# A change to a kernel

A Trainium2 kernel in Tile for eight cores. Each change is traced through the code before it is run; then its result is given, and at the end why.

## The inputs

From the reference program:

~~~python
kernel_name = 'mk_sandwich_d1_jaxref_r2_48c96b'
~~~

The reference program's inputs, by name, type and shape, before any split over the cores:

~~~text
L0_attn_r: bfloat16 [8, 2048, 512]
L0_attn_B_re: bfloat16 [64]
L0_attn_B_im: bfloat16 [64]
L0_attn_C_re: bfloat16 [512, 64]
L0_attn_C_im: bfloat16 [512, 64]
L0_attn_P_re: bfloat16 [64]
L0_attn_P_im: bfloat16 [64]
L0_attn_Q_re: bfloat16 [64]
L0_attn_Q_im: bfloat16 [64]
L0_attn_diag_re: bfloat16 [64]
L0_attn_diag_im: bfloat16 [64]
L0_attn_step: bfloat16 [1]
L0_attn_D: bfloat16 [1]
L0_ffn_wf: bfloat16 [512, 512]
L0_ffn_uf: bfloat16 [512, 512]
L0_ffn_bf: bfloat16 [512]
L0_ffn_wi: bfloat16 [512, 512]
L0_ffn_ui: bfloat16 [512, 512]
L0_ffn_bi: bfloat16 [512]
L0_ffn_wc: bfloat16 [512, 512]
L0_ffn_uc: bfloat16 [512, 512]
L0_ffn_bc: bfloat16 [512]
L0_ffn_wo: bfloat16 [512, 512]
L0_ffn_uo: bfloat16 [512, 512]
L0_ffn_bo: bfloat16 [512]
L0_ffn_in_c: bfloat16 [512]
~~~

## The kernel

This version passes the check below.

~~~python
import numpy as np
import ml_dtypes
import concourse.tile as tile
import concourse.bass as bass
from concourse import mybir
from concourse.libnrt import PhysicalAddress, get_dma_mask_from_physical, logical_to_physical_core_id
BF = mybir.dt.bfloat16
F32 = mybir.dt.float32
I32 = mybir.dt.int32
ALU = mybir.AluOpType
ACT = mybir.ActivationFunctionType
AX = mybir.AxisListType
ET = mybir.EngineType
G8 = [list(range(8))]
SEQ = 2048
EPS = 1e-5
CORES = ("core_a", "core_b", "hbm")
def input_shard_spec():
    s = {"L0_attn_C_re": (CORES, None), "L0_attn_C_im": (CORES, None)}
    return s
def _consts(nc):
    n = 64
    eye = np.eye(128, dtype=np.float32)
    jm = np.zeros((128, 128), np.float32)
    for i in range(n):
        jm[i, n + i] = -1.0
        jm[n + i, i] = 1.0
    sgn = np.ones((128, 1), np.float32)
    sgn[n:] = -1.0
    c32 = np.concatenate([eye, jm, sgn], axis=1)
    w = 2.0 * np.pi * np.arange(SEQ) / SEQ
    tab = np.stack([np.cos(w / 2), np.sin(w / 2)], axis=1).astype(np.float32)
    tab[SEQ // 2, 0] = 0.0
    return (
        nc.inline_tensor(c32, name="c32"),
        nc.inline_tensor(eye.astype(ml_dtypes.bfloat16), name="eyeb"),
        nc.inline_tensor(tab, name="ftab"),
    )
def raw(i):
    return getattr(i, "ins", i)
def _rows(t, off, n, parts=128):
    return bass.AP(tensor=t, offset=off, ap=[[0, parts], [1, n]])
def kernel(tc, ins, outs):
    nc = tc.nc
    V, S, P, T = nc.vector, nc.scalar, nc.gpsimd, nc.tensor
    x = ins["L0_attn_r"]
    out = outs[0]
    c32d, eyebd, ftabd = _consts(nc)
    kd = nc.dram_tensor("kd", [159, 64], BF)
    pa_ = lambda k: ins["L0_attn_" + k]
    pf_ = lambda k: ins["L0_ffn_" + k]
    def tt(o, a, b, op, e=None):
        return (e or V).tensor_tensor(o, a, b, op)
    def rsqrt(pool, var, n, tag, e=None):
        e = e or V
        xh = pool.tile([128, n], F32, name="xh" + tag)
        y = pool.tile([128, n], F32, name="ry" + tag)
        t = pool.tile([128, n], F32, name="rt" + tag)
        e.tensor_scalar(xh[:], var, EPS, 0.5, ALU.add, ALU.mult)
        e.tensor_scalar(y[:].bitcast(I32), xh[:].bitcast(I32), -0.5, float(0x5F3759DF - 0x00400000), ALU.mult, ALU.add)
        for _ in range(2):
            if n == 1 and e is V:
                V.scalar_tensor_tensor(t[:], y[:], xh[:], y[:], ALU.mult, ALU.mult)
            else:
                tt(t[:], y[:], y[:], ALU.mult, e)
                tt(t[:], t[:], xh[:], ALU.mult, e)
            e.tensor_scalar(t[:], t[:], -1.0, 1.5, ALU.mult, ALU.add)
            tt(y[:], y[:], t[:], ALU.mult, e)
        return y
    from contextlib import ExitStack
    with ExitStack() as st:
        keep = st.enter_context(tc.sbuf_pool(name="keep", bufs=1))
        tmp = st.enter_context(tc.sbuf_pool(name="tmp", bufs=2))
        psA = st.enter_context(tc.psum_pool(name="psA", bufs=6))
        psB = st.enter_context(tc.psum_pool(name="psB", bufs=2))
        def bank(dt=F32, pool=None, name="big"):
            return (pool or psA).tile([128, 512 if dt == F32 else 1024], dt, name=name)
        xb = [keep.tile([128, 8, 512], BF, name=f"xb{k}") for k in range(2)]
        gr = [keep.tile([128, 8, 8, 64], BF, name=f"gr{k}") for k in range(2)]
        usa = keep.tile([128, 2, 8, 8, 64], BF, name="usa")
        us = [usa[:, k] for k in range(2)]
        zT = [keep.tile([128, 8, 4, 128], BF, name="zT0"), None]
        wall = keep.tile([128, 8, 4, 512], BF, name="wall")
        eyeb = keep.tile([128, 128], BF, name="eyeb_s")
        b16 = keep.tile([128, 16], F32, name="b16")
        bias0 = keep.tile([128, 12], F32, name="bias0")
        c0b = keep.tile([128, 4], BF, name="c0b")
        bor = keep.tile([1, 512], BF, name="bor")
        one = keep.tile([1, 128], BF, name="one")
        par_cm = tc.sbuf_pool(name="par", bufs=1)
        par = par_cm.__enter__()
        cv_cm = tc.sbuf_pool(name="cv", bufs=1)
        cv = cv_cm.__enter__()
        ur = cv.tile([128, 16, 8, 64], BF, name="ur")
        TT = cv.tile([128, 128, 64], BF, name="TT")
        QQ = cv.tile([128, 128, 64], BF, name="QQ")
        SS = cv.tile([128, 16, 8, 64], BF, name="SS")
        prow = par.tile([128, 8, 64], BF, name="prow")
        stp = par.tile([128, 2], BF, name="stp")
        ft = par.tile([128, 2, 2], F32, name="ft")
        c32 = par.tile([128, 257], F32, name="c32_s")
        crow = par.tile([64, 128], BF, name="crow")
        wn = ("wf", "wi", "wc", "wo", "uf", "ui", "uc", "uo")
        wst = gr[1][:, 0:4].rearrange("p t b h -> p t (b h)")
        nc.sync.dma_start(out=stp[:, 0:1], in_=_rows(pa_("step"), 0, 1))
        S.dma_start(out=prow[:, 0], in_=_rows(pa_("diag_re"), 0, 64))
        S.dma_start(out=prow[:, 1], in_=_rows(pa_("diag_im"), 0, 64))
        P.dma_start(out=prow[:, 4], in_=_rows(pa_("P_re"), 0, 64))
        P.dma_start(out=prow[:, 5], in_=_rows(pa_("P_im"), 0, 64))
        nc.sync.dma_start(out=prow[:, 2], in_=_rows(pa_("Q_re"), 0, 64))
        last_sp = nc.sync.dma_start(out=prow[:, 3], in_=_rows(pa_("Q_im"), 0, 64))
        P.dma_start(out=c32[:], in_=c32d[:, :])
        P.dma_start(out=eyeb[:], in_=eyebd[:, :])
        P.dma_start(out=prow[:, 6], in_=_rows(pa_("B_re"), 0, 64))
        P.dma_start(out=prow[:, 7], in_=_rows(pa_("B_im"), 0, 64))
        P.dma_start(out=crow[:, 0:64], in_=pa_("C_re")[:, :])
        P.dma_start(out=crow[:, 64:128], in_=pa_("C_im")[:, :])
        P.dma_start(out=stp[:, 1:2], in_=_rows(pa_("D"), 0, 1))
        with tc.issue_after(raw(last_sp)):
            for arm in tc.SwitchCoreId([ET.SP], n=128):
                r = arm.logical % 8
                def xload(k, b0):
                    for b in range(b0, b0 + 4):
                        nc.sync.dma_start(out=xb[k][:, b], in_=bass.AP(
                            tensor=x, offset=(b * 2048 + k * 1024 + r * 128 + 63) * 512,
                            ap=[[64 * 512, 2], [-512, 64], [1, 512]]))
                xload(0, 0)
                nc.sync.dma_start(out=ft[:], in_=ftabd[256 * r:256 * r + 256, :].rearrange("(j p) c -> p j c", p=128))
                nc.sync.dma_start(out=wst, in_=pf_(wn[r])[:, :].rearrange("(j p) c -> p j c", p=128))
                xload(0, 4)
                xload(1, 0)
                xload(1, 4)
        N = 64
        _n = [0]
        def scr(shape):
            return tmp.tile([128] + shape, F32, name="scr%d" % int(np.prod(shape)))
        def ptile(shape, dt=F32):
            _n[0] += 1
            return par.tile([128] + shape, dt, name=f"pp{_n[0]}")
        ht = ptile([1]); nht = ptile([1])
        V.tensor_scalar(ht[:], stp[:, 0:1], 1e-6, 0.5, ALU.max, ALU.mult)
        V.tensor_scalar(nht[:], ht[:], -1.0, None, ALU.mult)
        P3 = ptile([3, N]); Q3 = ptile([3, N])
        V.tensor_copy(Q3[:, 1:3], prow[:, 2:4])
        V.tensor_scalar(Q3[:, 0], prow[:, 3], -1.0, None, ALU.mult)
        V.tensor_copy(P3[:, 1:3], prow[:, 4:6])
        V.tensor_scalar(P3[:, 0], prow[:, 5], -1.0, None, ALU.mult)
        B2 = ptile([2, N]); V.tensor_copy(B2[:], prow[:, 6:8])
        B3n = ptile([N]); V.tensor_scalar(B3n[:], prow[:, 7], -1.0, None, ALU.mult)
        eye = c32[:, 0:128]; jm = c32[:, 128:256]; sgn = c32[:, 256:257]
        bc = lambda ap, k: ap.unsqueeze(1).to_broadcast([128, k, N])
        def cmul(o, ar, ai, b3, e=None):
            t = scr([2, N])
            tt(o, bc(ar, 2), b3[:, 1:3], ALU.mult, e)
            tt(t[:], bc(ai, 2), b3[:, 0:2], ALU.mult, e)
            tt(o, o, t[:], ALU.add, e)
        hl = ptile([2, N])
        V.tensor_scalar(hl[:], prow[:, 0:2], ht[:], None, ALU.mult)
        omr = ptile([N]); V.tensor_scalar(omr[:], hl[:, 0], -1.0, 1.0, ALU.mult, ALU.add)
        dd = ptile([2, N])
        s1 = ptile([N]); s2 = scr([N])
        tt(s1[:], omr[:], omr[:], ALU.mult); tt(s2[:], hl[:, 1], hl[:, 1], ALU.mult)
        tt(s1[:], s1[:], s2[:], ALU.add); V.reciprocal(s1[:], s1[:])
        tt(dd[:, 0], omr[:], s1[:], ALU.mult); tt(dd[:, 1], hl[:, 1], s1[:], ALU.mult)
        dP = ptile([3, N]); dQ = ptile([3, N])
        cmul(dP[:, 1:3], dd[:, 0], dd[:, 1], P3)
        V.tensor_scalar(dP[:, 0], dP[:, 2], -1.0, None, ALU.mult)
        cmul(dQ[:, 1:3], dd[:, 0], dd[:, 1], Q3, P)
        dQc = ptile([3, N])
        P.tensor_copy(dQc[:, 0], dQ[:, 2]); P.tensor_copy(dQc[:, 1], dQ[:, 1])
        P.tensor_scalar(dQc[:, 2], dQ[:, 2], -1.0, None, ALU.mult)
        qd = ptile([2, N]); cmul(qd[:], Q3[:, 1], Q3[:, 2], dP)
        sq = ptile([2]); V.tensor_reduce(sq[:], qd[:], AX.X, ALU.add)
        V.tensor_scalar(sq[:], sq[:], ht[:], None, ALU.mult)
        V.tensor_scalar(sq[:, 0:1], sq[:, 0:1], 1.0, None, ALU.add)
        sq2 = ptile([2]); tt(sq2[:], sq[:], sq[:], ALU.mult)
        sm = ptile([1]); tt(sm[:], sq2[:, 0:1], sq2[:, 1:2], ALU.add); V.reciprocal(sm[:], sm[:])
        kap = ptile([2])
        V.tensor_scalar(sm[:], sm[:], ht[:], None, ALU.mult)
        V.tensor_scalar(kap[:, 0:1], sq[:, 0:1], sm[:], -2.0, ALU.mult, ALU.mult)
        V.tensor_scalar(kap[:, 1:2], sq[:, 1:2], sm[:], 2.0, ALU.mult, ALU.mult)
        kP = ptile([3, N]); kt_ = ptile([2, N])
        V.tensor_scalar(kt_[:], dP[:, 0:2], kap[:, 1:2], None, ALU.mult)
        V.scalar_tensor_tensor(kP[:, 1:3], dP[:, 1:3], kap[:, 0:1], kt_[:], ALU.mult, ALU.add)
        V.tensor_scalar(kP[:, 0], kP[:, 2], -1.0, None, ALU.mult)
        d2 = ptile([2, N])
        P.tensor_scalar(d2[:, 0], dd[:, 0], 2.0, -1.0, ALU.mult, ALU.add)
        P.tensor_scalar(d2[:, 1], dd[:, 1], 2.0, None, ALU.mult)
        v2 = lambda ap: ap.rearrange("p (a n) -> p a n", a=2)
        di_ = scr([128]); dj_ = scr([128]); dA = ptile([128]); dAT = ptile([128])
        tt(v2(di_[:]), v2(eye), bc(d2[:, 0], 2), ALU.mult, P)
        tt(v2(dj_[:]), v2(jm), bc(d2[:, 1], 2), ALU.mult, P)
        tt(dA[:], di_[:], dj_[:], ALU.add, P)
        tt(dAT[:], di_[:], dj_[:], ALU.subtract, P)
        row = lambda t, a: t[0:1, a:a + 2].rearrange("p a n -> p (a n)")
        pA = bank(name="aux", pool=psB)
        T.matmul(pA[:, 0:128], row(kP, 1), row(dQc, 1), start=True, stop=False)
        T.matmul(pA[:, 0:128], row(kP, 0), row(dQc, 0), start=False, stop=True)
        T.matmul(pA[:, 128:256], row(dQc, 1), row(kP, 1), start=True, stop=False)
        T.matmul(pA[:, 128:256], row(dQc, 0), row(kP, 0), start=False, stop=True)
        def lnx(k, na):
            mv = tmp.tile([128, 8, 2], F32, name="mvx")
            sa = tmp.tile([128, 8, 2], F32, name="sax")
            for b in range(na):
                jk = gr[0][:, b].rearrange("p b h -> p (b h)")
                S.activation(jk, xb[k][:, b], ACT.Identity, accum_out=sa[:, b, 0:1])
                jk = gr[0][:, b].rearrange("p b h -> p (b h)")
                S.activation(jk, xb[k][:, b], ACT.Square, accum_out=sa[:, b, 1:2])
            for b in range(na, 8):
                bs = tmp.tile([128, 6], F32, name="bs")
                V.bn_stats(bs[:], xb[k][:, b])
                V.bn_aggr(mv[:, b], bs[:])
            if na:
                V.tensor_scalar(mv[:, 0:na], sa[:, 0:na], 1.0 / 512, None, ALU.mult)
                m2 = tmp.tile([128, 8], F32, name="m2x")
                tt(m2[:, 0:na], mv[:, 0:na, 0], mv[:, 0:na, 0], ALU.mult)
                tt(mv[:, 0:na, 1], mv[:, 0:na, 1], m2[:, 0:na], ALU.subtract)
            rs = rsqrt(tmp, mv[:, :, 1], 8, "x")
            nm = tmp.tile([128, 8], F32, name="nmx")
            V.scalar_tensor_tensor(nm[:], mv[:, :, 0], -1.0, rs[:], ALU.mult, ALU.mult)
            for b in range(8):
                o = us[k][:, :, b, :]
                i_ = xb[k][:, b].rearrange("p (s h) -> p s h", s=8)
                if b < na:
                    S.activation(o, i_, ACT.Identity, scale=rs[:, b:b + 1], bias=nm[:, b:b + 1])
                else:
                    V.tensor_scalar(o, i_, mv[:, b, 0:1], rs[:, b:b + 1], ALU.subtract, ALU.mult)
        def a2a_u(k):
            with tc.collective(replica_groups=G8, shared_outs=[ur[:]], sems=1, stream=f"u{k}") as cc:
                o = ur[:, 8 * k:8 * k + 8].rearrange("p r b h -> p r (b h)")
                inc = cc.remote_dma_broadcast_einops(
                    o, us[k].rearrange("p s b h -> p s (b h)"), remote_sem=cc.sems[0],
                    rearrange="R p S f -> S p R f")
                cc.wait_inc(cc.sems[0], inc, acquire=[ur[:, 8 * k:8 * k + 8]])
        wsd = gr[1][:, 4:8].rearrange("p t b h -> p t (b h)")
        bst = par.tile([16, 128], BF, name="bst")
        for i, k in enumerate(("bf", "bi", "bc", "in_c")):
            P.dma_start(out=bst[4 * i:4 * i + 4, :], in_=pf_(k)[:].rearrange("(a p) -> a p", p=128))
        P.dma_start(out=bor[:], in_=bass.AP(tensor=pf_("bo"), offset=0, ap=[[512, 1], [1, 512]]))
        def wpiece(kt, eng):
            pt = bank(BF)
            for j in range(4):
                T.transpose(pt[:, j * 128:j * 128 + 128], wst[:, j, kt * 128:kt * 128 + 128], eyeb[:])
            eng(wsd[:, kt], pt[:, 0:512])
            with tc.collective(replica_groups=G8, shared_outs=[wall[:, :, kt]], sems=1, stream=f"w{kt}") as cc:
                inc = cc.remote_dma_broadcast_einops(
                    wall[:, :, kt], wsd[:, kt], remote_sem=cc.sems[0], repeat="R p f -> S p R f")
                cc.wait_inc(cc.sems[0], inc, acquire=[wall[:, :, kt]])
        AP_ = {}
        AA = ptile([2, 128])
        tt(AA[:, 0], pA[:, 0:128], dA[:], ALU.add)
        tt(AA[:, 1], pA[:, 128:256], dAT[:], ALU.add)
        A1T = AA[:, 1]
        AP_[1] = (AA[:, 0], AA[:, 1])
        m = 1
        while m < 128:
            a, aT = AP_[m]
            pq = bank(name="aux", pool=psB)
            T.matmul(pq[:, 0:128], aT, a, start=True, stop=True)
            T.matmul(pq[:, 128:256], a, aT, start=True, stop=True)
            n2 = ptile([2, 128])
            V.tensor_copy(n2[:].rearrange("p a n -> p (a n)"), pq[:, 0:256])
            AP_[2 * m] = (n2[:, 0], n2[:, 1])
            m *= 2
        ncs = ptile([2]); V.tensor_scalar(ncs[:], ft[:, :, 0], -1.0, None, ALU.mult)
        EE = ptile([2, 2, N])
        for j in range(2):
            V.tensor_scalar(EE[:, j, 0], hl[:, 0], ncs[:, j:j + 1], None, ALU.mult)
            V.tensor_scalar(EE[:, j, 1], hl[:, 1], ncs[:, j:j + 1], ft[:, j, 1:2], ALU.mult, ALU.add)
        E2 = scr([2, 2, N]); tt(E2[:], EE[:], EE[:], ALU.mult)
        rm = ptile([2, N]); tt(rm[:], E2[:, :, 0], E2[:, :, 1], ALU.add)
        V.reciprocal(rm[:], rm[:])
        V3 = ptile([2, 3, N])
        tt(V3[:, :, 1], EE[:, :, 0], rm[:], ALU.mult)
        tt(V3[:, :, 0], EE[:, :, 1], rm[:], ALU.mult)
        V.tensor_scalar(V3[:, :, 2], V3[:, :, 0], -1.0, None, ALU.mult)
        QX = ptile([2, 2, N])
        B3 = ptile([3, N])
        V.tensor_copy(B3[:, 1:3], B2[:]); V.tensor_copy(B3[:, 0], B3n[:])
        cmul(QX[:, 0], Q3[:, 1], Q3[:, 2], B3)
        cmul(QX[:, 1], Q3[:, 1], Q3[:, 2], P3)
        kk = ptile([2, 2, 2])
        for j in range(2):
            t1 = scr([2, 2, N]); t2 = scr([2, 2, N])
            for c in range(2):
                tt(t1[:, c], bc(QX[:, c, 0], 2), V3[:, j, 1:3], ALU.mult)
                tt(t2[:, c], bc(QX[:, c, 1], 2), V3[:, j, 0:2], ALU.mult)
            tt(t1[:], t1[:], t2[:], ALU.add)
            V.tensor_reduce(kk[:, j], t1[:], AX.X, ALU.add)
        hc = ptile([2]); V.tensor_scalar(hc[:], ft[:, :, 0], ht[:], None, ALU.mult)
        for j in range(2):
            V.tensor_scalar(kk[:, j], kk[:, j], hc[:, j:j + 1], None, ALU.mult)
        V.tensor_scalar(kk[:, :, 1, 0], kk[:, :, 1, 0], 1.0, None, ALU.add)
        D2 = ptile([2, 2]); tt(D2[:], kk[:, :, 1], kk[:, :, 1], ALU.mult)
        dr = ptile([2]); tt(dr[:], D2[:, :, 0], D2[:, :, 1], ALU.add); V.reciprocal(dr[:], dr[:])
        q = ptile([2, 2])
        a1 = ptile([2, 2]); a2 = ptile([2, 2])
        tt(a1[:], kk[:, :, 0], kk[:, :, 1], ALU.mult)
        tt(q[:, :, 0], a1[:, :, 0], a1[:, :, 1], ALU.add)
        tt(a2[:, :, 0], kk[:, :, 0, 1], kk[:, :, 1, 0], ALU.mult)
        tt(a2[:, :, 1], kk[:, :, 0, 0], kk[:, :, 1, 1], ALU.mult)
        tt(q[:, :, 1], a2[:, :, 0], a2[:, :, 1], ALU.subtract)
        tt(q[:], q[:], dr[:].unsqueeze(2).to_broadcast([128, 2, 2]), ALU.mult)
        R1 = ptile([2, 2]); R2 = ptile([2, 2])
        V.tensor_scalar(R1[:, :, 0], ft[:, :, 0], ht[:], 1.0 / SEQ, ALU.mult, ALU.mult)
        V.tensor_scalar(R2[:, :, 0], ft[:, :, 1], ht[:], 1.0 / SEQ, ALU.mult, ALU.mult)
        m1 = ptile([2, 4])
        tt(m1[:, :, 0], R1[:, :, 0], q[:, :, 0], ALU.mult)
        tt(m1[:, :, 1], R2[:, :, 0], q[:, :, 1], ALU.mult)
        tt(m1[:, :, 2], R1[:, :, 0], q[:, :, 1], ALU.mult)
        tt(m1[:, :, 3], R2[:, :, 0], q[:, :, 0], ALU.mult)
        tt(R1[:, :, 1], m1[:, :, 0], m1[:, :, 1], ALU.subtract)
        tt(R2[:, :, 1], m1[:, :, 2], m1[:, :, 3], ALU.add)
        pab = bank(name="aux", pool=psB)
        for j in range(2):
            T.matmul(pab[:, 0:2], V3[:, j, 1:3].rearrange("p a n -> p (a n)"), R1[:, j], start=j == 0, stop=False)
            T.matmul(pab[:, 0:2], V3[:, j, 0:2].rearrange("p a n -> p (a n)"), R2[:, j], start=False, stop=j == 1)
        ab = ptile([2]); ab8 = ptile([8, 2])
        V.tensor_copy(ab[:], pab[:, 0:2])
        MB = ptile([128]); MP = ptile([128]); mt1 = scr([128]); mt2 = scr([128])
        tt(v2(mt1[:]), v2(eye), bc(B2[:, 0], 2), ALU.mult, P)
        tt(v2(mt2[:]), v2(jm), bc(B2[:, 1], 2), ALU.mult, P)
        tt(MB[:], mt1[:], mt2[:], ALU.subtract, P)
        mt3 = scr([128]); mt4 = scr([128])
        tt(v2(mt3[:]), v2(eye), bc(P3[:, 1], 2), ALU.mult, P)
        tt(v2(mt4[:]), v2(jm), bc(P3[:, 2], 2), ALU.mult, P)
        tt(MP[:], mt4[:], mt3[:], ALU.subtract, P)
        wpiece(0, S.copy)
        wpiece(1, S.copy)
        with tc.collective(replica_groups=G8, shared_outs=[ab8[:]], sems=1, stream="ab") as cc:
            inc = cc.remote_dma_broadcast_einops(ab8[:], ab[:], remote_sem=cc.sems[0], repeat="R p f -> S p R f")
            cc.wait_inc(cc.sems[0], inc, acquire=[ab8[:]])
        A128T = ptile([128], BF)
        V.tensor_copy(A128T[:], AP_[128][1])
        Ab = {}
        for m in (16, 32, 64):
            Ab[m] = ptile([128], BF)
            V.tensor_copy(Ab[m][:], AP_[m][0])
        z7 = ptile([64], BF)
        P.memset(z7[0:31], 0.0)
        nc.sync.dma_start(out=kd[0:31, :], in_=z7[0:31])
        Drow = ptile([64]); e0 = ptile([128])
        P.memset(e0[0:1], 0.0); P.memset(e0[0:1, 0:1], 1.0)
        V.tensor_copy(Drow[:], stp[:, 1:2].to_broadcast([128, 64]))
        P.memset(TT[0:32, 0:32], 0.0)
        P.memset(TT[64:128, 0:64], 0.0)
        P.memset(TT[64:96, 64:96], 0.0)
        P.memset(SS[:, 0], 0.0)
        P.memset(one[:], 1.0)
        pc = bank(BF, name="aux", pool=psB)
        T.transpose(pc[:, 0:64], crow[:], eyeb[0:64, 0:64])
        Ctf = ptile([64])
        V.tensor_scalar(Ctf[:], pc[:, 0:64], sgn, None, ALU.mult)
        lnx(0, 8)
        a2a_u(0)
        lnx(1, 0)
        a2a_u(1)
        pt = bank(BF)
        T.transpose(pt[:, 0:16], bst[:], eyeb[0:16, 0:16])
        V.tensor_copy(b16[:], pt[:, 0:16])
        V.tensor_copy(c0b[:], pt[:, 12:16])
        abr = ptile([2])
        V.tensor_reduce(abr[:], ab8[:].rearrange("p r c -> p c r"), AX.X, ALU.add)
        pX = bank(name="aux", pool=psB)
        T.matmul(pX[:, 0:1], MB[:], abr[:, 0:1], start=True, stop=False)
        T.matmul(pX[:, 0:1], MP[:], abr[:, 1:2], start=False, stop=True)
        GG = ptile([128])
        V.tensor_copy(GG[:, 0:1], pX[:, 0:1])
        m = 1
        while m < 128:
            pg = bank(name="aux", pool=psB)
            T.matmul(pg[:, 0:m], AP_[m][1], GG[:, 0:m], start=True, stop=True)
            V.tensor_copy(GG[:, m:2 * m], pg[:, 0:m])
            m *= 2
        pk = bank(name="aux", pool=psB)
        T.matmul(pk[:, 0:64], GG[:], Ctf[:], start=True, stop=False)
        T.matmul(pk[:, 0:64], e0[0:1, :], Drow[0:1, :], start=False, stop=True)
        kT = ptile([64], BF)
        V.tensor_copy(kT[:], pk[:, 0:64])
        nc.sync.dma_start(out=kd[31:159, :], in_=kT[:])
        tl = [None, None]
        for j, (q0, q1, p0, p1) in enumerate(((0, 64, 32, 128), (32, 64, 0, 32), (96, 128, 64, 96), (64, 128, 96, 128))):
            eng = S if j % 2 else nc.sync
            tl[j % 2] = eng.dma_start(out=TT[q0:q1, p0:p1].rearrange("p a h -> p (a h)"),
                          in_=bass.AP(tensor=kd, offset=0, ap=[[64, q1 - q0], [1, (p1 - p0) * 64]]))
        Gp = ptile([2, 64])
        V.tensor_copy(Gp[:], GG[:].rearrange("p (a b) -> p a b", b=64)[:, ::-1, :])
        pw = bank(name="aux", pool=psB)
        T.matmul(pw[:, 0:128], Gp[:].rearrange("p a b -> p (a b)"), A1T, start=True, stop=True)
        W = ptile([128], BF)
        V.tensor_copy(W[:], pw[:, 0:128])
        Qf = ptile([16, 64])
        V.tensor_copy(Qf[:, 0], Ctf[:])
        m = 1
        while m < 16:
            pq = bank()
            T.matmul(pq[:, 0:64 * m], AP_[m][0], Qf[:, 0:m].rearrange("p a h -> p (a h)"), start=True, stop=True)
            S.copy(Qf[:, m:2 * m].rearrange("p a h -> p (a h)"), pq[:, 0:64 * m])
            m *= 2
        V.tensor_copy(QQ[:, 0:16], Qf[:])
        m = 16
        ev = 0
        while m < 128:
            for c in range(0, m, 8):
                pq = bank()
                T.matmul(pq[:], Ab[m][:], QQ[:, c:c + 8].rearrange("p a h -> p (a h)"), start=True, stop=True)
                o = QQ[:, m + c:m + c + 8].rearrange("p a h -> p (a h)")
                (S.copy if ev % 2 else V.tensor_copy)(o, pq[:])
                ev += 1
            m *= 2
        wpiece(2, S.copy)
        with tc.issue_after(raw(tl[1])):
            wpiece(3, S.copy)
        with tc.issue_after(raw(tl[0])):
          for arm in tc.SwitchCoreId([ET.SP], n=128):
              r = arm.logical % 8
              for k in range(2):
                nc.sync.dma_start(out=xb[k][:], in_=x[:, k * 1024 + r * 128:k * 1024 + r * 128 + 128, :].rearrange("b p h -> p b h"))
        lhs = lambda w, kt, mt: wall[:, w, kt, mt * 128:mt * 128 + 128]
        rhsw = lambda w, kt: wall[:, w, kt, :]
        gs = us
        for i in range(15):
            uu = ur[:, i].rearrange("p b h -> p (b h)")
            for hf in range(2):
                cs = slice(256 * hf, 256 * hf + 256)
                ps = bank()
                T.matmul(ps[:, 0:256], W[:], uu[:, cs], start=True, stop=i == 0)
                if i > 0:
                    T.matmul(ps[:, 0:256], A128T[:], SS[:, i].rearrange("p b h -> p (b h)")[:, cs], start=False, stop=True)
                (S.copy if hf else V.tensor_copy)(SS[:, i + 1].rearrange("p b h -> p (b h)")[:, cs], ps[:, 0:256])
        for hb in range(16):
            py = bank()
            pv = py[:].rearrange("p (h i b) -> p h i b", h=4, i=16)
            for hh in range(4):
                h = hb * 4 + hh
                T.matmul(pv[:, hh], TT[:, :, h], ur[:, :, :, h], start=True, stop=False)
                T.matmul(pv[:, hh], QQ[:, :, h], SS[:, :, :, h], start=False, stop=True)
            S.activation(usa[:, :, :, :, hb * 4:hb * 4 + 4].rearrange("p k i b h -> p h (k i b)"),
                         py[:].rearrange("p (h c) -> p h c", h=4), ACT.Gelu)
        for k in range(2):
            with tc.collective(replica_groups=G8, shared_outs=[gr[k][:]], sems=1, stream=f"g{k}") as cc:
                inc = cc.remote_dma_broadcast_einops(
                    gr[k][:].rearrange("p r b h -> p r (b h)"), us[k].rearrange("p s b h -> p s (b h)"),
                    remote_sem=cc.sems[0], rearrange="R p S f -> S p R f")
                cc.wait_inc(cc.sems[0], inc, acquire=[gr[k][:]])
        pb = bank(name="aux", pool=psB)
        for g in range(3):
            for mt in range(4):
                for kt in range(4):
                    T.matmul(pb[:, 4 * g + mt:4 * g + mt + 1], lhs(4 + g, kt, mt), c0b[:, kt:kt + 1],
                             start=kt == 0, stop=kt == 3)
        tt(bias0[:], pb[:, 0:12], b16[:, 0:12], ALU.add)
        cv_cm.__exit__(None, None, None)
        par_cm.__exit__(None, None, None)
        late = st.enter_context(tc.sbuf_pool(name="late", bufs=1))
        land = late.tile([128, 8, 7, 512], BF, name="land")
        zT[1] = late.tile([128, 8, 4, 128], BF, name="zT1")
        ost = [us[k].rearrange("p s b h -> p s (b h)") for k in range(2)]
        def ln2(k, ts, fast):
            n = len(ts)
            mv = tmp.tile([128, 2, 2], F32, name="mvl")
            eP = V if fast else P
            gs_ = []
            for j, t in enumerate(ts):
                g = tmp.tile([128, 512], BF, name=f"g{j}")
                gs_.append(g)
                bs = tmp.tile([128, 6], F32, name="bs")
                V.tensor_copy(g[:].rearrange("p (r h) -> p r h", r=8), gr[k][:, :, t, :])
                V.bn_stats(bs[:], g[:]); V.bn_aggr(mv[:, j], bs[:])
            rs = rsqrt(tmp, mv[:, 0:n, 1], n, "s")
            mv2 = tmp.tile([128, 2, 2], F32, name="mvl2")
            for j, t in enumerate(ts):
                g = gs_[j]
                V.tensor_scalar(g[:], g[:],
                                mv[:, j, 0:1], rs[:, j:j + 1], ALU.subtract, ALU.mult)
                tt(xb[k][:, t], xb[k][:, t], g[:], ALU.add, eP)
                bs2 = tmp.tile([128, 6], F32, name="bs")
                V.bn_stats(bs2[:], xb[k][:, t]); V.bn_aggr(mv2[:, j], bs2[:])
            rs2 = rsqrt(tmp, mv2[:, 0:n, 1], n, "s")
            for j, t in enumerate(ts):
                z = tmp.tile([128, 512], BF, name="z")
                V.tensor_scalar(z[:], xb[k][:, t], mv2[:, j, 0:1], rs2[:, j:j + 1], ALU.subtract, ALU.mult)
                pt = bank(BF, name="aux", pool=psB)
                for kt in range(4):
                    T.transpose(pt[:, kt * 128:kt * 128 + 128], z[:, kt * 128:kt * 128 + 128], eyeb[:])
                S.copy(zT[k][:, t].rearrange("p t r -> p (t r)"), pt[:, 0:512])
        gate_f = (ACT.Sigmoid, ACT.Sigmoid, ACT.Tanh)
        def xpart(k, t, mt):
            pg = bank()
            for g in range(3):
                for kt in range(4):
                    T.matmul(pg[:, g * 128:g * 128 + 128], lhs(g, kt, mt), zT[k][:, t, kt], start=g == 0 and kt == 0,
                             stop=(t == 0 and g == 2 and kt == 3))
            return pg
        def cpart(mt, pg, c, kts):
            for kt in kts:
                for g in range(3):
                    T.matmul(pg[:, g * 128:g * 128 + 128], lhs(4 + g, kt, mt), c[:, kt], start=False,
                             stop=g == 2 and kt == 3)
        def gates(t, mts, pgs, c, cn):
            m0, n = mts[0], len(mts)
            fig = tmp.tile([128, 3, 2, 128], BF, name="fig")
            for j, mt in enumerate(mts):
                for g in range(3):
                    bb = (bias0 if t == 0 else b16)[:, 4 * g + mt:4 * g + mt + 1]
                    S.activation(fig[:, g, j], pgs[mt][:, g * 128:g * 128 + 128], gate_f[g], bias=bb)
            tt(fig[:, 1, 0:n], fig[:, 1, 0:n], fig[:, 2, 0:n], ALU.mult)
            if t == 0:
                for j, mt in enumerate(mts):
                    V.scalar_tensor_tensor(cn[:, mt], fig[:, 0, j], b16[:, 12 + mt:13 + mt], fig[:, 1, j], ALU.mult, ALU.add)
            else:
                tt(fig[:, 0, 0:n], fig[:, 0, 0:n], c[:, m0:m0 + n], ALU.mult)
                tt(cn[:, m0:m0 + n], fig[:, 0, 0:n], fig[:, 1, 0:n], ALU.add)
        cus = {}
        def outprep(k, c):
            pcu = bank(name="aux", pool=psB)
            for kt in range(4):
                T.matmul(pcu[:], c[:, kt], rhsw(7, kt), start=kt == 0, stop=False)
            T.matmul(pcu[:], one[:], bor[:], start=False, stop=True)
            cus[k] = tmp.tile([128, 512], BF, name="cu")
            V.tensor_copy(cus[k][:], pcu[:])
        def outtiles(k, ts):
            mv = tmp.tile([128, 2, 2], F32, name="mvo")
            n = len(ts)
            hs = []
            for j, t in enumerate(ts):
                po = bank(name="aux", pool=psB) if k == 0 else bank()
                for kt in range(4):
                    T.matmul(po[:], zT[k][:, t, kt], rhsw(3, kt), start=kt == 0, stop=False)
                T.matmul(po[:], eyeb[:], cus[k][:], start=False, stop=True)
                hh = tmp.tile([128, 512], BF, name=f"g{j}")
                hs.append(hh)
                S.activation(hh[:], po[:], ACT.Tanh)
                bs = tmp.tile([128, 6], F32, name="bs")
                V.bn_stats(bs[:], hh[:]); V.bn_aggr(mv[:, j], bs[:])
            rs = rsqrt(tmp, mv[:, 0:n, 1], n, "o")
            for j, t in enumerate(ts):
                hh = hs[j]
                V.tensor_scalar(hh[:], hh[:], mv[:, j, 0:1], rs[:, j:j + 1], ALU.subtract, ALU.mult)
                tt(ost[k][:, t], hh[:], xb[k][:, t], ALU.add, P if k == 0 else V)
        def send(k):
            with tc.collective(replica_groups=G8, shared_outs=[land[:]], sems=8, stream=f"o{k}") as cc:
                for arm in tc.SwitchCoreId([ET.Pool, ET.SP], n=128):
                    r = arm.logical % 8
                    tgt = logical_to_physical_core_id(arm.logical - r)
                    pa = PhysicalAddress.from_phys(tgt, node_id=arm.node_id_4)
                    if r != 0:
                        mask = get_dma_mask_from_physical(arm.pa.phys, tgt)
                        for t in range(8):
                            cc.remote_dma(land[:, t, r - 1], ost[k][:, t], remote_sem=cc.sems[t], pid=pa.pnc,
                                          routing_id=pa.rid, dma_engine_mask=mask)
                    else:
                        cc.wait_entry_barrier(synchronizes=[land[:]])
                        tot = sum(get_dma_mask_from_physical(logical_to_physical_core_id(arm.logical + j), tgt).bit_count()
                                  for j in range(1, 8))
                        for t in range(8):
                            base = 1024 * k
                            nc.sync.dma_start(out=out[t, base:base + 128], in_=ost[k][:, t])
                            cc.wait_inc(cc.sems[t], tot, acquire=[land[:, t]])
                            nc.sync.dma_start(out=out[t, base + 128:base + 1024].rearrange("(j p) h -> p j h", p=128),
                                              in_=land[:, t])
        ln2(0, [0], True)
        ln2(0, [1], True)
        ln2(0, [2, 3], True)
        c = None
        pgs = [xpart(0, 0, mt) for mt in range(4)]
        for s in range(16):
            k, t = s // 8, s % 8
            cn = tmp.tile([128, 4, 128], BF, name="cst")
            nxt = []
            nk, nt = (s + 1) // 8, (s + 1) % 8
            K3 = (0, 1, 2)
            if t > 0:
                cpart(0, pgs[0], c, K3)
                cpart(1, pgs[1], c, K3)
                cpart(0, pgs[0], c, (3,))
                cpart(1, pgs[1], c, (3,))
            gates(t, (0, 1), pgs, c, cn)
            if s < 15:
                nxt.append(xpart(nk, nt, 0))
            for mt in (2, 3):
                if t > 0:
                    cpart(mt, pgs[mt], c, range(4))
                gates(t, (mt,), pgs, c, cn)
                if s < 15:
                    nxt.append(xpart(nk, nt, mt - 1))
            if s < 15:
                nxt.append(xpart(nk, nt, 3))
            pgs = nxt
            c = cn
            if t == 7:
                outprep(k, c)
            if s % 2 == 0 and s + 4 < 16:
                ln2((s + 4) // 8, [(s + 4) % 8, (s + 5) % 8], s >= 10)
            if 8 <= s < 12:
                outtiles(0, [2 * (s - 8), 2 * (s - 8) + 1])
            if s == 11:
                send(0)
        for t in range(8):
            outtiles(1, [t])
        send(1)
~~~

## The check

Each version is built for the chip and then run in the instruction-level simulator with its race detector on. The run must end, and the outputs must be finite and agree with the reference within bounds. A version can fail by a data race, a semaphore race, a deadlock, NaN or inf, wrong values, a read of memory that it has not written, or a refusal by the build. The simulator fills memory that was never written with NaN and refuses most reads of bytes that still belong to an earlier tile. Tile gives a tile its slot at its first write; tiles of one tag take their slots in the order in which the code first writes them, while other ready work may be reordered; a deadlock over slots is found when the kernel is built.

## Change 1, to the kernel above

~~~diff
--- before.py
+++ after.py
@@ -137,48 +137,55 @@
         def ptile(shape, dt=F32):
             _n[0] += 1
             return par.tile([128] + shape, dt, name=f"pp{_n[0]}")
+        dz = ptile([512], BF)
+        V.memset(dz[:], 0.0)
+        pd = bank()
+        def warm(n):
+            for _ in range(n):
+                T.matmul(pd[:], dz[:, 0:128], dz[:], start=True, stop=True)
+        warm(14)
         ht = ptile([1]); nht = ptile([1])
         V.tensor_scalar(ht[:], stp[:, 0:1], 1e-6, 0.5, ALU.max, ALU.mult)
         V.tensor_scalar(nht[:], ht[:], -1.0, None, ALU.mult)
-        P3 = ptile([3, N]); Q3 = ptile([3, N])
-        V.tensor_copy(Q3[:, 1:3], prow[:, 2:4])
-        V.tensor_scalar(Q3[:, 0], prow[:, 3], -1.0, None, ALU.mult)
-        V.tensor_copy(P3[:, 1:3], prow[:, 4:6])
-        V.tensor_scalar(P3[:, 0], prow[:, 5], -1.0, None, ALU.mult)
-        B2 = ptile([2, N]); V.tensor_copy(B2[:], prow[:, 6:8])
-        B3n = ptile([N]); V.tensor_scalar(B3n[:], prow[:, 7], -1.0, None, ALU.mult)
         eye = c32[:, 0:128]; jm = c32[:, 128:256]; sgn = c32[:, 256:257]
         bc = lambda ap, k: ap.unsqueeze(1).to_broadcast([128, k, N])
         def cmul(o, ar, ai, b3, e=None):
-            t = scr([2, N])
+            t = tmp.tile([128, 2, N], F32, name="scrp" if e is P else "scrv")
             tt(o, bc(ar, 2), b3[:, 1:3], ALU.mult, e)
             tt(t[:], bc(ai, 2), b3[:, 0:2], ALU.mult, e)
             tt(o, o, t[:], ALU.add, e)
-        hl = ptile([2, N])
-        V.tensor_scalar(hl[:], prow[:, 0:2], ht[:], None, ALU.mult)
-        omr = ptile([N]); V.tensor_scalar(omr[:], hl[:, 0], -1.0, 1.0, ALU.mult, ALU.add)
-        dd = ptile([2, N])
-        s1 = ptile([N]); s2 = scr([N])
-        tt(s1[:], omr[:], omr[:], ALU.mult); tt(s2[:], hl[:, 1], hl[:, 1], ALU.mult)
-        tt(s1[:], s1[:], s2[:], ALU.add); V.reciprocal(s1[:], s1[:])
-        tt(dd[:, 0], omr[:], s1[:], ALU.mult); tt(dd[:, 1], hl[:, 1], s1[:], ALU.mult)
-        dP = ptile([3, N]); dQ = ptile([3, N])
+        om = ptile([2, N]); oq = ptile([2, N]); dd = ptile([2, N]); s1 = ptile([N])
+        V.tensor_scalar(om[:, 0], prow[:, 0], nht[:], 1.0, ALU.mult, ALU.add)
+        V.tensor_scalar(om[:, 1], prow[:, 1], ht[:], None, ALU.mult)
+        tt(oq[:], om[:], om[:], ALU.mult)
+        tt(s1[:], oq[:, 0], oq[:, 1], ALU.add)
+        V.reciprocal(s1[:], s1[:])
+        tt(dd[:], om[:], bc(s1[:], 2), ALU.mult)
+        P3 = ptile([3, N]); Q3 = ptile([3, N])
+        V.tensor_copy(P3[:, 1:3], prow[:, 4:6])
+        V.tensor_scalar(P3[:, 0], prow[:, 5], -1.0, None, ALU.mult)
+        V.tensor_copy(Q3[:, 1:3], prow[:, 2:4])
+        V.tensor_scalar(Q3[:, 0], prow[:, 3], -1.0, None, ALU.mult)
+        QX = ptile([2, 3, N])
+        cmul(QX[:, 1, 1:3], Q3[:, 1], Q3[:, 2], P3)
+        V.tensor_scalar(QX[:, 1, 0], QX[:, 1, 2], -1.0, None, ALU.mult)
+        dP = ptile([3, N]); dQ = ptile([3, N]); qd = ptile([2, N])
+        cmul(qd[:], dd[:, 0], dd[:, 1], QX[:, 1])
+        sq = ptile([2]); V.tensor_reduce(sq[:], qd[:], AX.X, ALU.add)
         cmul(dP[:, 1:3], dd[:, 0], dd[:, 1], P3)
         V.tensor_scalar(dP[:, 0], dP[:, 2], -1.0, None, ALU.mult)
         cmul(dQ[:, 1:3], dd[:, 0], dd[:, 1], Q3, P)
         dQc = ptile([3, N])
         P.tensor_copy(dQc[:, 0], dQ[:, 2]); P.tensor_copy(dQc[:, 1], dQ[:, 1])
         P.tensor_scalar(dQc[:, 2], dQ[:, 2], -1.0, None, ALU.mult)
-        qd = ptile([2, N]); cmul(qd[:], Q3[:, 1], Q3[:, 2], dP)
-        sq = ptile([2]); V.tensor_reduce(sq[:], qd[:], AX.X, ALU.add)
-        V.tensor_scalar(sq[:], sq[:], ht[:], None, ALU.mult)
-        V.tensor_scalar(sq[:, 0:1], sq[:, 0:1], 1.0, None, ALU.add)
+        V.tensor_scalar(sq[:, 0:1], sq[:, 0:1], ht[:], 1.0, ALU.mult, ALU.add)
+        V.tensor_scalar(sq[:, 1:2], sq[:, 1:2], ht[:], None, ALU.mult)
         sq2 = ptile([2]); tt(sq2[:], sq[:], sq[:], ALU.mult)
         sm = ptile([1]); tt(sm[:], sq2[:, 0:1], sq2[:, 1:2], ALU.add); V.reciprocal(sm[:], sm[:])
         kap = ptile([2])
         V.tensor_scalar(sm[:], sm[:], ht[:], None, ALU.mult)
+        V.tensor_scalar(kap[:, 1:2], sq[:, 1:2], sm[:], 2.0, ALU.mult, ALU.mult)
         V.tensor_scalar(kap[:, 0:1], sq[:, 0:1], sm[:], -2.0, ALU.mult, ALU.mult)
-        V.tensor_scalar(kap[:, 1:2], sq[:, 1:2], sm[:], 2.0, ALU.mult, ALU.mult)
         kP = ptile([3, N]); kt_ = ptile([2, N])
         V.tensor_scalar(kt_[:], dP[:, 0:2], kap[:, 1:2], None, ALU.mult)
         V.scalar_tensor_tensor(kP[:, 1:3], dP[:, 1:3], kap[:, 0:1], kt_[:], ALU.mult, ALU.add)
@@ -198,33 +205,34 @@
         T.matmul(pA[:, 0:128], row(kP, 0), row(dQc, 0), start=False, stop=True)
         T.matmul(pA[:, 128:256], row(dQc, 1), row(kP, 1), start=True, stop=False)
         T.matmul(pA[:, 128:256], row(dQc, 0), row(kP, 0), start=False, stop=True)
-        def lnx(k, na):
+        def lnx_a(k):
             mv = tmp.tile([128, 8, 2], F32, name="mvx")
             sa = tmp.tile([128, 8, 2], F32, name="sax")
-            for b in range(na):
+            for b in range(8):
                 jk = gr[0][:, b].rearrange("p b h -> p (b h)")
                 S.activation(jk, xb[k][:, b], ACT.Identity, accum_out=sa[:, b, 0:1])
-                jk = gr[0][:, b].rearrange("p b h -> p (b h)")
                 S.activation(jk, xb[k][:, b], ACT.Square, accum_out=sa[:, b, 1:2])
-            for b in range(na, 8):
+            P.tensor_scalar(mv[:], sa[:], 1.0 / 512, None, ALU.mult)
+            m2 = tmp.tile([128, 8], F32, name="m2x")
+            tt(m2[:], mv[:, :, 0], mv[:, :, 0], ALU.mult, P)
+            tt(mv[:, :, 1], mv[:, :, 1], m2[:], ALU.subtract, P)
+            rs = rsqrt(tmp, mv[:, :, 1], 8, "xa", P)
+            nm = tmp.tile([128, 8], F32, name="nmx")
+            tt(nm[:], mv[:, :, 0], rs[:], ALU.mult, P)
+            P.tensor_scalar(nm[:], nm[:], -1.0, None, ALU.mult)
+            for b in range(8):
+                S.activation(us[k][:, :, b, :], xb[k][:, b].rearrange("p (s h) -> p s h", s=8), ACT.Identity,
+                             scale=rs[:, b:b + 1], bias=nm[:, b:b + 1])
+        def lnx_v(k):
+            mv = tmp.tile([128, 8, 2], F32, name="mvx")
+            for b in range(8):
                 bs = tmp.tile([128, 6], F32, name="bs")
                 V.bn_stats(bs[:], xb[k][:, b])
                 V.bn_aggr(mv[:, b], bs[:])
-            if na:
-                V.tensor_scalar(mv[:, 0:na], sa[:, 0:na], 1.0 / 512, None, ALU.mult)
-                m2 = tmp.tile([128, 8], F32, name="m2x")
-                tt(m2[:, 0:na], mv[:, 0:na, 0], mv[:, 0:na, 0], ALU.mult)
-                tt(mv[:, 0:na, 1], mv[:, 0:na, 1], m2[:, 0:na], ALU.subtract)
             rs = rsqrt(tmp, mv[:, :, 1], 8, "x")
-            nm = tmp.tile([128, 8], F32, name="nmx")
-            V.scalar_tensor_tensor(nm[:], mv[:, :, 0], -1.0, rs[:], ALU.mult, ALU.mult)
             for b in range(8):
-                o = us[k][:, :, b, :]
-                i_ = xb[k][:, b].rearrange("p (s h) -> p s h", s=8)
-                if b < na:
-                    S.activation(o, i_, ACT.Identity, scale=rs[:, b:b + 1], bias=nm[:, b:b + 1])
-                else:
-                    V.tensor_scalar(o, i_, mv[:, b, 0:1], rs[:, b:b + 1], ALU.subtract, ALU.mult)
+                V.tensor_scalar(us[k][:, :, b, :], xb[k][:, b].rearrange("p (s h) -> p s h", s=8),
+                                mv[:, b, 0:1], rs[:, b:b + 1], ALU.subtract, ALU.mult)
         def a2a_u(k):
             with tc.collective(replica_groups=G8, shared_outs=[ur[:]], sems=1, stream=f"u{k}") as cc:
                 o = ur[:, 8 * k:8 * k + 8].rearrange("p r b h -> p r (b h)")
@@ -257,34 +265,37 @@
             a, aT = AP_[m]
             pq = bank(name="aux", pool=psB)
             T.matmul(pq[:, 0:128], aT, a, start=True, stop=True)
-            T.matmul(pq[:, 128:256], a, aT, start=True, stop=True)
+            mm = T.matmul(pq[:, 128:256], a, aT, start=True, stop=True)
+            with tc.issue_after(raw(mm)):
+                warm(1)
             n2 = ptile([2, 128])
             V.tensor_copy(n2[:].rearrange("p a n -> p (a n)"), pq[:, 0:256])
             AP_[2 * m] = (n2[:, 0], n2[:, 1])
             m *= 2
         ncs = ptile([2]); V.tensor_scalar(ncs[:], ft[:, :, 0], -1.0, None, ALU.mult)
-        EE = ptile([2, 2, N])
+        hlr = ptile([N]); V.tensor_scalar(hlr[:], prow[:, 0], ht[:], None, ALU.mult)
+        EE = ptile([2, 2, N]); E2 = ptile([2, 2, N])
         for j in range(2):
-            V.tensor_scalar(EE[:, j, 0], hl[:, 0], ncs[:, j:j + 1], None, ALU.mult)
-            V.tensor_scalar(EE[:, j, 1], hl[:, 1], ncs[:, j:j + 1], ft[:, j, 1:2], ALU.mult, ALU.add)
-        E2 = scr([2, 2, N]); tt(E2[:], EE[:], EE[:], ALU.mult)
+            S.activation(EE[:, j, 0], hlr[:], ACT.Identity, scale=ncs[:, j:j + 1])
+            S.activation(EE[:, j, 1], om[:, 1], ACT.Identity, scale=ncs[:, j:j + 1], bias=ft[:, j, 1:2])
+        S.activation(E2[:].rearrange("p a b n -> p (a b n)"), EE[:].rearrange("p a b n -> p (a b n)"), ACT.Square)
         rm = ptile([2, N]); tt(rm[:], E2[:, :, 0], E2[:, :, 1], ALU.add)
         V.reciprocal(rm[:], rm[:])
         V3 = ptile([2, 3, N])
         tt(V3[:, :, 1], EE[:, :, 0], rm[:], ALU.mult)
         tt(V3[:, :, 0], EE[:, :, 1], rm[:], ALU.mult)
         V.tensor_scalar(V3[:, :, 2], V3[:, :, 0], -1.0, None, ALU.mult)
-        QX = ptile([2, 2, N])
         B3 = ptile([3, N])
-        V.tensor_copy(B3[:, 1:3], B2[:]); V.tensor_copy(B3[:, 0], B3n[:])
-        cmul(QX[:, 0], Q3[:, 1], Q3[:, 2], B3)
-        cmul(QX[:, 1], Q3[:, 1], Q3[:, 2], P3)
+        B2 = B3[:, 1:3]
+        P.tensor_copy(B3[:, 1:3], prow[:, 6:8])
+        P.tensor_scalar(B3[:, 0], prow[:, 7], -1.0, None, ALU.mult)
+        cmul(QX[:, 0, 1:3], Q3[:, 1], Q3[:, 2], B3, P)
         kk = ptile([2, 2, 2])
         for j in range(2):
             t1 = scr([2, 2, N]); t2 = scr([2, 2, N])
             for c in range(2):
-                tt(t1[:, c], bc(QX[:, c, 0], 2), V3[:, j, 1:3], ALU.mult)
-                tt(t2[:, c], bc(QX[:, c, 1], 2), V3[:, j, 0:2], ALU.mult)
+                tt(t1[:, c], bc(QX[:, c, 1], 2), V3[:, j, 1:3], ALU.mult)
+                tt(t2[:, c], bc(QX[:, c, 2], 2), V3[:, j, 0:2], ALU.mult)
             tt(t1[:], t1[:], t2[:], ALU.add)
             V.tensor_reduce(kk[:, j], t1[:], AX.X, ALU.add)
         hc = ptile([2]); V.tensor_scalar(hc[:], ft[:, :, 0], ht[:], None, ALU.mult)
@@ -310,7 +321,7 @@
         tt(m1[:, :, 2], R1[:, :, 0], q[:, :, 1], ALU.mult)
         tt(m1[:, :, 3], R2[:, :, 0], q[:, :, 0], ALU.mult)
         tt(R1[:, :, 1], m1[:, :, 0], m1[:, :, 1], ALU.subtract)
-        tt(R2[:, :, 1], m1[:, :, 2], m1[:, :, 3], ALU.add)
+        last_f = tt(R2[:, :, 1], m1[:, :, 2], m1[:, :, 3], ALU.add)
         pab = bank(name="aux", pool=psB)
         for j in range(2):
             T.matmul(pab[:, 0:2], V3[:, j, 1:3].rearrange("p a n -> p (a n)"), R1[:, j], start=j == 0, stop=False)
@@ -324,7 +335,7 @@
         mt3 = scr([128]); mt4 = scr([128])
         tt(v2(mt3[:]), v2(eye), bc(P3[:, 1], 2), ALU.mult, P)
         tt(v2(mt4[:]), v2(jm), bc(P3[:, 2], 2), ALU.mult, P)
-        tt(MP[:], mt4[:], mt3[:], ALU.subtract, P)
+        last_mp = tt(MP[:], mt4[:], mt3[:], ALU.subtract, P)
         wpiece(0, S.copy)
         wpiece(1, S.copy)
         with tc.collective(replica_groups=G8, shared_outs=[ab8[:]], sems=1, stream="ab") as cc:
@@ -342,18 +353,20 @@
         Drow = ptile([64]); e0 = ptile([128])
         P.memset(e0[0:1], 0.0); P.memset(e0[0:1, 0:1], 1.0)
         V.tensor_copy(Drow[:], stp[:, 1:2].to_broadcast([128, 64]))
-        P.memset(TT[0:32, 0:32], 0.0)
-        P.memset(TT[64:128, 0:64], 0.0)
-        P.memset(TT[64:96, 64:96], 0.0)
-        P.memset(SS[:, 0], 0.0)
-        P.memset(one[:], 1.0)
+        with tc.issue_after(raw(last_mp)):
+            P.memset(TT[0:32, 0:32], 0.0)
+            P.memset(TT[64:128, 0:64], 0.0)
+            P.memset(TT[64:96, 64:96], 0.0)
+            P.memset(SS[:, 0], 0.0)
+            P.memset(one[:], 1.0)
         pc = bank(BF, name="aux", pool=psB)
         T.transpose(pc[:, 0:64], crow[:], eyeb[0:64, 0:64])
         Ctf = ptile([64])
         V.tensor_scalar(Ctf[:], pc[:, 0:64], sgn, None, ALU.mult)
-        lnx(0, 8)
+        lnx_a(0)
         a2a_u(0)
-        lnx(1, 0)
+        with tc.issue_after(raw(last_f)):
+            lnx_v(1)
         a2a_u(1)
         pt = bank(BF)
         T.transpose(pt[:, 0:16], bst[:], eyeb[0:16, 0:16])
~~~

### Trace

1. Hunks in order.
 - Top of the parameter block: adds `dz` (par, bf16 [512]), `pd = bank()` (psA tag "big") and `warm(14)`; `cmul` scratch moves from `scr128` to tmp tags `scrp`/`scrv`.
 - `hl`, `omr`, `B2`, `B3n` and `s2` go; `om`, `oq` and `QX` [2,3,N] come; `qd` is formed from `QX[:, 1]`.
 - `lnx` splits into `lnx_a` (ScalarE plus Pool, tag "xa") and `lnx_v` (VectorE).
 - The doubling loop gains `warm(1)` under `issue_after(raw(mm))`.
 - `hlr` is new; `E2` becomes a ptile; EE and E2 are made on ScalarE; `B3` and `QX[:, 0, 1:3]` are made on Pool; the `kk` indices shift by one.
 - `last_f` and `last_mp` are named; the memsets and `lnx_v(1)` are queued after them.

2. Does `pd` starve the "big" tag? Its first write is `warm(14)` and its last is the seventh `warm(1)`, at m=64. psA has 6 slots, and the next "big" tile is first written in `wpiece(0, ...)`, which follows. Nothing reads `pd`; its writers are all TensorE. 6 + 2 banks of 2 KiB make 8, unchanged. `dz` is filled by `V.memset(dz[:], 0.0)` before the first matmul. The operands are [128,128] and [128,512] bf16 into one fp32 bank, which is legal. The tag closes.

3. Can `warm(1)` form a cycle? The edge runs from `mm` to a later TensorE instruction that reads only `dz`. `mm` depends on `a`, `aT` and a psB slot, never on `pd`. The edge points forward, so there is no cycle.

4. Is the complex arithmetic the same? Before: dd.re = (1 - ht·re)·s1 and dd.im = ht·im·s1. After: `om[:, 0]` is prow0·nht + 1, with nht = -ht, and `om[:, 1]` is prow1·ht; `tt(dd[:], om[:], bc(s1[:], 2), ...)` gives both rows. Equal.
 The old `qd` was Q·(d·P); the new one is d·(Q·P). `cmul` reads `b3[:,1:3]` = (re, im) and `b3[:,0:2]` = (-im, re). `QX[:, 1, 0]` is written with the negated index 2 before the read. Equal up to rounding.

5. Do the shifted `kk` reads hit written rows? For c=0, indices 1 and 2 come from `cmul(QX[:, 0, 1:3], ..., P)`; for c=1, from the earlier VectorE `cmul`. `QX[:, 0, 0]` is never written and never read. j=0 and j=1 read the same rows. `B2 = B3[:, 1:3]` makes `B2[:, 0]` the real row and `B2[:, 1]` the imaginary one, so MB keeps its meaning. No remaining printed line names `hl`, `omr` or `B3n`.

6. EE: `EE[:, j, 0]` = hlr·ncs, the old product; `EE[:, j, 1]` = om1·ncs + ft1, and om1 equals the old `hl[:, 1]`. ACTIVATE computes func(scale·in + bias) with [128,1] pointers, so the operands are legal by the Trainium skill's ScalarE page. E2 is the square over 256 elements. All operands are SBUF. Values hold.

7. `lnx_a`: each b writes `sa[:, b, 0:1]` and `sa[:, b, 1:2]`, at b=0, b=4 and b=7 alike, so `sa` is full before Pool scales it. Variance, rsqrt and `nm` = -mean·rs follow on Pool, all in SBUF. rsqrt with e=P takes the two-`tt` branch because `e is V` is false. The int32 bitcast step converts an fp32 result; a different rounding of the last bit of the seed would be absorbed by two Newton steps. The output x·rs + nm matches the old na=8 form. `lnx_v(1)` is the old na=0 path.

8. Ordering edges: `last_mp` is a Pool subtract over eye, jm and P3, and `last_f` is a VectorE add from the q/R chain; neither depends on the memsets or on `lnx_v`. Both edges go forward. mvx holds two tiles in two slots.

9. Does SBUF still hold? Bytes per partition, tiles rounded to 32 B.
 - keep: xb, gr and usa 49152; zT0 8192; wall 32768; small tiles 1696. Total 91808.
 - cv: ur, TT, QQ and SS at 16384 each, 65536.
 - tmp, per buffer: scr128 512, scr256 1024, scrp 512, scrv 512 = 2560; mvx, sax, m2x, nmx, bs 224; four rsqrt tags of 96 = 384; mvl, mvl2, mvo 96; g0, g1, z, cst, cu 5120; fig 1536. Total 9920, times 2 = 19840.

10. par, fixed tiles: prow 1024, c32 1056, crow 256, bst 256, stp and ft 64 = 2656.
 ptiles up to kt_: dz 1024, ht/nht 64, om/oq/dd/s1 1792, P3/Q3 1536, QX 1536, dP/dQ 1536, qd 512, sq 32, dQc 768, sq2/sm/kap 96, kP 768, kt_ 512 = 10176.
 Then d2 512, dA/dAT 1024, AA 1024, seven n2 7168, ncs 32, hlr 256, EE/E2 2048, rm 512, V3 1536, B3 768 bring 25056. The small ones, kk to ab8, add 416; MB/MP 1024; A128T and Ab 1024; z7, Drow, e0, Ctf and abr 1184; GG, kT, Gp, W and Qf 5504. Total 34208, with the fixed tiles 36864.

11. Sum while cv and par are open: 91808 + 65536 + 19840 + 36864 = 214048. The Trainium skill's SBUF page gives 224 KiB active less a 16 KiB descriptor scratch, 212992 bytes. The total is 1056 over.
 Check against the passing version: tmp loses scrp, scrv and the "xa" tags (1120) and regains scr64 (256), so 9056·2 = 18112; par loses dz, om, oq, the QX growth, hlr and E2 (3840) and regains B2, B3n, hl and omr (1536), so 34560. That sums to 210016, which fits by 2976. Growth is 4032, more than the room.
 Without rounding the small tiles the new total drops by roughly 0.9 KB, to about 213.2 kB, still slightly above. cv and par close only after `bias0`, so `late` relieves nothing here; late tags such as fig and cst belong to tmp's own slots throughout.

12. Weighing: order, values and first writes all closed. The remaining fault is space: `dz`, E2 as a ptile and the two doubled scratch tags overrun a nearly full SBUF by about 1 KiB. The uncertainty is the exact usable limit, stated as approximate, and how the pools are laid out. The forecast is a refusal at allocation; if the limit is slightly looser, the riskiest new access is the `QX` index shift, closed by `cmul(QX[:, 0, 1:3], ...)`.

Verdict before the run: the build refuses it (chance of passing: 36 in 100).

### Result

The version was refused by the build.

~~~text
ValueError: Not enough space for pool "cv" with 64 kb per partition, max_allocated=0 in MemoryType.SB. There was 62.8125 kb per partition left
Pool allocated at kernel.py:111
~~~

## Trying a fix

Step 11 found the overrun. For `cv` the message gives 64 KiB requested and 62.8125 left, so 1216 bytes are missing, against 1056 in the trace. `scrp` costs 1024 over two slots and `E2` as a ptile another 1024; neither saving alone suffices, so both must return to existing tags.

~~~diff
--- before.py
+++ after.py
@@ -151,5 +151,5 @@
         bc = lambda ap, k: ap.unsqueeze(1).to_broadcast([128, k, N])
         def cmul(o, ar, ai, b3, e=None):
-            t = tmp.tile([128, 2, N], F32, name="scrp" if e is P else "scrv")
+            t = tmp.tile([128, 2, N], F32, name="scr128" if e is P else "scrv")
             tt(o, bc(ar, 2), b3[:, 1:3], ALU.mult, e)
             tt(t[:], bc(ai, 2), b3[:, 0:2], ALU.mult, e)
@@ -275,5 +275,5 @@
         ncs = ptile([2]); V.tensor_scalar(ncs[:], ft[:, :, 0], -1.0, None, ALU.mult)
         hlr = ptile([N]); V.tensor_scalar(hlr[:], prow[:, 0], ht[:], None, ALU.mult)
-        EE = ptile([2, 2, N]); E2 = ptile([2, 2, N])
+        EE = ptile([2, 2, N]); E2 = scr([2, 2, N])
         for j in range(2):
             S.activation(EE[:, j, 0], hlr[:], ACT.Identity, scale=ncs[:, j:j + 1])
~~~

The edits free 2048 bytes, 832 beyond the shortage. `scr128` now serves only Pool scratch, and the VectorE `cmul` keeps `scrv`, so the split by engine survives. `E2` takes a `scr256` slot and is last read by `rm`, before `t2` reuses that slot, so no slot cycle appears. The `late` pool still fits where `par` and `cv` stood. What remains is a fault in the new ordering edges or the Pool rsqrt that the refusal hid. Chance of passing: 86 in 100.

The patched version passed the check.

The patched version passed, though it was not run on a chip. The patch cures the fault for the check. The two hunks were not tested apart. Given up is only the separate storage of `scrp` and `E2`; ScalarE still makes `E2`. "both must return to existing tags" is false: 1216 bytes can be found elsewhere, for instance by giving `scrp` and `scrv` both to `scr128`, which also frees 2048.

## Why change 1 failed

The rule is the allocator's, and the message shows it at work: every pool open at once must fit together in a partition. `cv` itself did not grow. `par` grew by a net 2304 and `tmp` by 864 in each of two buffers, 4032 in all. What protected these lines before the change was spare room alone: 4032 - 1216 = 2816 bytes in the passing kernel.

On a chip. The build refuses this version, so no program exists and nothing reaches a chip.

The trace in hindsight. The forecast was right. Steps 9 to 11 decided it by adding the pools in bytes. Step 11, "1056 over", is false: the message gives 65536 - 64320 = 1216. Step 11, "fits by 2976", is false by the same 160 bytes: 2816. Those 160 bytes are accounted for neither by the printed tiles nor by the assumed limit of 212992, and the message does not say which is off. The growth of 4032 is right. The result settles that the open pools do not fit; the message gives the bytes left for `cv`, not the usable limit itself. The values and orders closed in steps 2 to 8 were not run in the refused version; the patched version keeps those lines, apart from the tags of the Pool `cmul` scratch and `E2`, and passed.

To carry over. When a change adds tiles and tmp tags beside a nearly full SBUF, sum every pool open at once in bytes, count each tmp tag times its buffers, and compare the growth with the room the passing kernel had.
